# A change to a kernel

A Trainium2 kernel in raw Bass. Each change is traced through the code before it is run; then its result is given, and at the end why.

## The inputs

The reference program's inputs, by name, type and shape:

~~~text
L0_attn_x: float32 [1, 4096, 256]
L0_attn_Wq: float32 [256, 256]
L0_attn_bq: float32 [256]
L0_attn_Wk: float32 [256, 256]
L0_attn_bk: float32 [256]
L0_attn_Wv: float32 [256, 256]
L0_attn_bv: float32 [256]
L0_attn_Wo: float32 [256, 256]
L0_attn_bo: float32 [256]
L0_ffn_w1_w: float32 [1024, 256]
L0_ffn_w1_s: float32 [1024]
L0_ffn_w2_w: float32 [1024, 256]
L0_ffn_w2_s: float32 [1024]
L0_ffn_h1_w: float32 [1024, 1024]
L0_ffn_h1_s: float32 [1024]
L0_ffn_h2_w: float32 [1024, 1024]
L0_ffn_h2_s: float32 [1024]
L0_ffn_w3_w: float32 [256, 1024]
L0_ffn_w3_s: float32 [256]
~~~

## The kernel

This version passes the check below. Parts that the changes do not touch are left out, as marked.

~~~python
import concourse.bass as bass
from concourse import mybir
from contextlib import ExitStack
import numpy as np
F32 = mybir.dt.float32
F32R = mybir.dt.float32r
BF16 = mybir.dt.bfloat16
ACT = mybir.ActivationFunctionType
ALU = mybir.AluOpType
AX = mybir.AxisListType
P = 128
T = 4096
D = 256
DH = D // P
HEADS = 16
HD = D // HEADS
CH = 512
NCH = T // CH
TPC = CH // P
NT = T // P
QUAD = 4
NQUAD = HEADS // QUAD
F = 1024
FK = F // P
VW = HD + 1
VROW = HEADS * VW + (32 - VW)
PARTS = 3
TERMS = [(0, 0), (0, 1), (1, 0), (1, 1), (0, 2), (2, 0)]
SROWS = HD * len(TERMS)
TURN = -1
TURN_LAG = 4
SLACK = 28 * CH
FIRST_EARLY = 3
FIRST_AHEAD = 4
RING_R = 4
RING_K = 3
RING_P = 4
MASKED = -1e30
EPS = 1e-5
def project(nc, block, keep, io, qp_d, kp_d, v_d, front):
    PAIRS = 2
    NU = PAIRS * NCH
    BUFS = 3
    SLOTS = 3
    with ExitStack() as ctx:
        def sb(name, shape, dt=F32):
            return ctx.enter_context(nc.sbuf_tensor("pr_" + name, shape, dt))
        def sem(name):
            return keep.enter_context(nc.semaphore("pr_" + name))
        w = [sb(f"w{a}", [P, DH, D]) for a in "qkv"]
        bias = sb("bias", [P, 2 * PAIRS])
        xt = sb("xt", [P, BUFS, DH, CH])
        cos = sb("cos", [P, BUFS, CH])
        sin = sb("sin", [P, BUFS, CH])
        lin = sb("lin", [P, 2, 2, CH])
        t1 = sb("t1", [P, 2, 2, CH])
        t2 = sb("t2", [P, 2, CH])
        full = sb("full", [P, 2, 2, CH])
        rest = sb("rest", [P, 2, 2, CH])
        parts = sb("parts", [P, SLOTS, PARTS, 2, CH], BF16)
        vals = sb("vals", [P, 2, 2, HEADS, VW])
        main_ps = [ctx.enter_context(nc.psum_tensor(f"pr_main{i}", [P, CH], F32)) for i in range(4)]
# ... lines 63 to 69 stand in the diff
        v_ones = sem("v_ones")
        main_ready = sem("main_ready")
        lin_ready = sem("lin_ready")
        t1_ready = sem("t1_ready")
        t2_ready = sem("t2_ready")
        full_ready = sem("full_ready")
        hi_ready = sem("hi_ready")
        rest_ready = sem("rest_ready")
        mid_ready = sem("mid_ready")
        parts_ready = sem("parts_ready")
        parts_stored = [sem(f"parts_stored{s}") for s in range(SLOTS)]
        v_ready = sem("v_ready")
        v_taken = sem("v_taken")
        v_stored = [sem(f"v_stored{s}") for s in range(2)]
        def load_weight(queue, i, name):
            queue.dma_start(w[i][:, :, :], io[name].rearrange("(c p) o -> p c o", p=P)).then_inc(w_loaded[i], 16)
        def load(queue, n):
            u = n % BUFS
            queue.dma_start(xt[:, u, :, :], io["xT"][n]).then_inc(x_loaded[u], 16)
            queue.dma_start(cos[:, u, :], io["cos"][n]).then_inc(cos_loaded[u], 16)
            queue.dma_start(sin[:, u, :], io["sin"][n]).then_inc(sin_loaded[u], 16)
        @block.tensor
        def _(pe):
            def main(g):
                n, m = divmod(g, PAIRS)
                if m == 0:
                    pe.wait_ge(x_loaded[n % BUFS], 16 * (n // BUFS + 1))
                if n == 0:
                    pe.wait_ge(w_loaded[m], 16)
# ... lines 99 to 104 stand in the diff
                                                start=(c == 0), stop=(c == DH - 1))
                    last.then_inc(main_ready, 1)
            def values(n, i):
                if n == 0 and i == 0:
                    pe.wait_ge(w_loaded[2], 16)
                if n > 0:
                    pe.wait_ge(v_taken, 2 * (n - 1) + i + 1)
                for j in range(2):
                    tile = slice((2 * i + j) * P, (2 * i + j + 1) * P)
                    for c in range(DH):
                        last = nc.tensor.matmul(v_ps[i][:, j, :], xt[:, n % BUFS, c, tile], w[2][:, c, :],
                                                start=(c == 0), stop=(c == DH - 1))
                last.then_inc(v_ready, 1)
            for g in range(NU):
                main(g)
                values(*divmod(g, PAIRS))
        @block.scalar
        def _(act):
            def linear(g):
                m = g % PAIRS
                for half in range(2):
# ... lines 126 to 135 stand in the diff
                else:
                    act.wait_ge(v_stored[i], 32 * n)
                act.wait_ge(v_ready, 2 * n + i + 1)
                nc.scalar.activation(vals[:, i, :, :, 0:HD], v_ps[i][:, :, :].rearrange("p j (h d) -> p j h d", d=HD), ACT.Copy
                                     ).then_inc(v_taken, 1)
            load_weight(act, 0, "WqT")
            act.dma_start(bias[:, :], io["bias"]).then_inc(bias_loaded, 16)
            act.dma_start(cos[:, 0, :], io["cos"][0]).then_inc(cos_loaded[0], 16)
# ... lines 144 to 150 stand in the diff
                    linear(g + 1)
                if g < NU:
                    take_values(*divmod(g, PAIRS))
                    act.wait_ge(full_ready, 2 * g + 2)
                    if g >= SLOTS:
                        act.wait_ge(parts_stored[g % SLOTS], 16 * 2 * (g // SLOTS))
                    nc.scalar.activation(parts[:, g % SLOTS, 0, :, :], full[:, g % 2, :, :], ACT.Copy).then_inc(hi_ready, 1)
                if g >= 1:
                    act.wait_ge(rest_ready, g)
                    nc.scalar.activation(parts[:, (g - 1) % SLOTS, 1, :, :], rest[:, (g - 1) % 2, :, :], ACT.Copy
                                         ).then_inc(mid_ready, 1)
                n, m = divmod(g, PAIRS)
# ... lines 163 to 169 stand in the diff
            nc.gpsimd.memset(vals[:, :, :, :, :], 1.0).then_inc(v_ones, 1)
            nc.gpsimd.memset(front.vq[:, NT * QUAD * VW:], 0.0).then_inc(front.pad_ready, 1)
            for g in range(NU):
                n, m = divmod(g, PAIRS)
                if m == 0:
                    pool.wait_ge(cos_loaded[n % BUFS], 16 * (n // BUFS + 1))
                for half in range(2):
                    pool.wait_ge(lin_ready, 2 * g + half + 1)
                    if g >= 2:
                        pool.wait_ge(full_ready, 2 * (g - 2) + half + 1)
                    nc.gpsimd.tensor_tensor(t1[:, g % 2, half, :], lin[:, g % 2, half, :], cos[:, n % BUFS, :], ALU.mult
                                            ).then_inc(t1_ready, 1)
# ... lines 182 to 199 stand in the diff
                        dve.wait_ge(parts_ready, g - 2)
# ... lines 201 to 207 stand in the diff
                                                ).then_inc(full_ready, 1)
                if 2 <= g:
                    dve.wait_ge(mid_ready, g - 1)
                    nc.vector.tensor_tensor(parts[:, (g - 2) % SLOTS, 2, :, :], rest[:, (g - 2) % 2, :, :],
                                            parts[:, (g - 2) % SLOTS, 1, :, :], ALU.subtract).then_inc(parts_ready, 1)
        @block.sync
        def _(sp):
            sp.dma_start(xt[:, 0, :, :], io["xT"][0]).then_inc(x_loaded[0], 16)
            load_weight(sp, 2, "WvT")
            load_weight(sp, 1, "WkT")
            for dst, src in ((front.ident32, "ident"), (front.mask32, "mask"), (front.causal, "causal")):
                sp.dma_start(dst[:, :], io[src]).then_inc(front.consts_loaded, 16)
            sp.dma_start(front.kst[SROWS:SROWS + PARTS, :, :].rearrange("p h t -> p (h t)").bitcast(F32), io["ones"]).then_inc(front.ones_loaded, 16)
            for g in range(NU):
                n, m = divmod(g, PAIRS)
                early = n - 2
                if 0 <= early < FIRST_EARLY:
                    if m == 0:
                        for slot in range(SLOTS):
                            sp.wait_ge(parts_stored[slot], 16 * 2 * len(range(slot, PAIRS * (early + 1), SLOTS)))
                    front.load_first(sp, qp_d, kp_d, early, range(m, len(TERMS), PAIRS))
                sp.wait_ge(parts_ready, g + 1)
                for half in range(2):
                    sp.dma_start((qp_d, kp_d)[m].rearrange("a (p f) n t -> f p a n t", f=2)[half, :, :, n, :],
                                 parts[:, g % SLOTS, :, half, :]).then_inc(parts_stored[g % SLOTS], 16)
                sp.wait_ge(v_taken, g + 1)
                for j in range(2):
                    sp.dma_start(v_d[:, :, n, 2 * m + j, :].rearrange("q p e -> p q e"),
                                 vals[:, m, j, :, :].rearrange("p (q h) e -> p q (h e)", q=NQUAD)
                                 ).then_inc(v_stored[m], 16)
            for s in range(SLOTS):
# ... lines 239 to 245 stand in the diff
    for quad in range(NQUAD):
        blocks += [(quad, c) for c in (range(NCH) if quad % 2 == 0 else reversed(range(NCH)))]
    units = [(n, i, h, s) for n, (_, c) in enumerate(blocks) for i in range(TPC) for h in range(QUAD) for s in range(c + 1)]
    groups = [(n, j) for n, (_, c) in enumerate(blocks) for j in range(TPC * (c + 1))]
    last_unit = {x[0]: k for k, x in enumerate(units)}
    turn_after = {min(k + TURN_LAG, len(units) - 1): n for n, k in last_unit.items()}
    rows = []
    for k, x in enumerate(units):
        rows.append(x)
        if k in turn_after:
            rows.append((turn_after[k], TURN, 0, 0))
    return blocks, rows, groups
def row_width(c, i, s):
    return CH if s < c else (i + 1) * P
def key_start(c, j):
    return max(0, j * P - c * CH)
def rows_before_keys(blocks, rows, groups):
    turn_at = {n: r for r, (n, i, _, _) in enumerate(rows) if i == TURN}
    size = [QUAD * TPC * (c * CH + (TPC + 1) * P // 2) for _, c in blocks]
    total = sum(size)
    before, r, row_cols, key_cols, start = [], 0, 0, 0, 0
    for n, j in groups:
        c = blocks[n][1]
        for h in range(QUAD):
            if (j, h) == (0, 0):
                start = key_cols
            rise = size[n + 1] if n + 1 < NQUAD * NCH else 0
            lead = size[n] + (key_cols - start) * (rise - size[n]) // size[n]
            if blocks[n][0] not in (0, NQUAD - 1):
                lead = max(size)
            goal = min(total, key_cols + lead + SLACK)
            while r < len(rows) and (row_cols < goal or rows[r][1] == TURN):
                m, i, _, s = rows[r]
                row_cols += 0 if i == TURN else row_width(blocks[m][1], i, s)
                r += 1
            assert r > turn_at[n]
            before.append(r)
            key_cols += CH - key_start(c, j)
    assert r == len(rows)
    return before
def attend(nc, block, keep, io, qp_d, kp_d, v_d, max_d, o_d, front, prep, projected):
    blocks, rows, groups = attend_plan()
    before = rows_before_keys(blocks, rows, groups)
    NB = len(blocks)
    NG = len(groups)
    last_row = {n: r for r, (n, i, _, _) in enumerate(rows) if i != TURN}
    turn_at = {n: r for r, (n, i, _, _) in enumerate(rows) if i == TURN}
    last_group = {n: g for g, (n, _) in enumerate(groups)}
    out_after = {min(g + 1, NG - 1): n for n, g in last_group.items()}
    diagonal_at = [r for r, (n, i, _, s) in enumerate(rows) if i != TURN and s == blocks[n][1]]
    diagonal = {r: k for k, r in enumerate(diagonal_at)}
    MR = PARTS * QUAD * TPC
    PREP_QUAD = NQUAD - 1
    prep_block = blocks.index((PREP_QUAD, NCH - 1))
    rows_done = min(g for g in range(NG) if before[QUAD * g + QUAD - 1] == len(rows))
    with ExitStack() as ctx:
        def sb(name, shape, dt=F32):
            return ctx.enter_context(nc.sbuf_tensor("at_" + name, shape, dt))
        def sem(name):
            return keep.enter_context(nc.semaphore("at_" + name))
        qst = [front.qst, sb("q_stack1", [P, NCH, QUAD, CH], BF16)]
        kst = [front.kst, sb("k_stack1", [P, QUAD, T], BF16)]
        vq = [front.vq, sb("values1", [P, NT * QUAD * VW + 32 - VW])]
        probs = sb("probs", [P, RING_P, QUAD, CH])
        outs = sb("outs", [P, 2, CH])
        ident32, mask32, masked = front.ident32, front.mask32, front.masked
        ident = sb("ident", [P, P], BF16)
        mask = sb("mask", [P, P], BF16)
        causal = front.causal
        segmax = sb("segmax", [P, 2, QUAD * TPC, NCH])
        negmax = sb("negmax", [P, QUAD * TPC])
        maxrest = sb("maxrest", [P, QUAD * TPC])
        maxparts = sb("maxparts", [P, 2, PARTS, QUAD * TPC], BF16)
        maxrows = sb("maxrows", [MR, 2, P], BF16)
        row_ps = [ctx.enter_context(nc.psum_tensor(f"at_row{i}", [P, CH], F32)) for i in range(RING_R)]
        key_ps = [ctx.enter_context(nc.psum_tensor(f"at_key{i}", [P, CH], F32)) for i in range(RING_K)]
        o_ps = ctx.enter_context(nc.psum_tensor("at_o", [P, CH], F32))
        consts_ready = sem("consts_ready")
        pad_ready = sem("pad_ready")
        ones_loaded = [front.ones_loaded, sem("ones_loaded1")]
# ... lines 326 to 340 left out
        def _(pool):
            def load(u, quad):
                q_v = qp_d.rearrange("a (q h d) n t -> a q d h n t", q=NQUAD, d=HD)
                k_v = kp_d.rearrange("a (q h d) n t -> a q d h (n t)", q=NQUAD, d=HD)
                start = 6 if quad == 1 else last_group[(quad - 1) * NCH - 1] + 1
                for r, (qa, ka) in enumerate(TERMS):
                    part = slice(r * HD, (r + 1) * HD)
# ... lines 348 to 354 left out
            for i in range(2):
                pool.wait_ge(*projected[f"v_stored{i}"])
# ... lines 357 to 373 left out
                sp.dma_start(qst[u][SROWS:SROWS + PARTS, c, :, :].rearrange("a h t -> a (h t)"), max_d[n]
                             ).then_inc(max_stored[n % 4], 16)
            def store_out(n):
                quad, c = blocks[n]
                sp.wait_ge(out_taken, n + 1)
                for h in range(QUAD):
                    sp.dma_start(o_d[c, :, quad * QUAD + h, :], outs[32 * h:32 * h + VW, n % 2, :]).then_inc(out_stored[n % 2], 16)
            sp.dma_start(kst[1][SROWS:SROWS + PARTS, :, :].rearrange("p h t -> p (h t)").bitcast(F32), io["ones"]).then_inc(ones_loaded[1], 16)
            for c in range(FIRST_EARLY, FIRST_AHEAD):
                front.load_first(sp, qp_d, kp_d, c)
            done = 0
            for g in range(NG):
                for h in range(QUAD):
                    for r in range(done, before[QUAD * g + h]):
                        n, i, _, _ = rows[r]
                        if i == TURN:
                            store_max(n)
                            if n + FIRST_AHEAD < NCH:
                                front.load_first(sp, qp_d, kp_d, n + FIRST_AHEAD)
                    done = before[QUAD * g + h]
                if g in out_after:
                    n = out_after[g]
                    store_out(n)
                    if n == prep_block:
                        prep.load_consts(sp)
                    if n == prep_block + 1:
                        sp.wait_ge(out_stored[prep_block % 2], 16 * QUAD * (prep_block // 2 + 1))
                        prep.load(sp, 0)
                if g == rows_done:
                    prep.spread(sp, 0)
            prep.store_x1(sp, 0)
        @block.tensor
        def _(pe):
            def row_unit(r):
                n, i, h, s = rows[r]
                if r >= RING_R:
                    pe.wait_ge(rows_taken, r - RING_R + 1)
                bank = row_ps[r % RING_R]
                if i == TURN:
                    if n == 0:
                        pe.wait_ge(consts_ready, 2)
                    pe.wait_ge(maxparts_ready, n + 1)
                    nc.tensor.matmul(bank[0:MR, 0:P], maxparts[:, n % 2, :, :].rearrange("p a r -> p (a r)"), ident[:, :],
                                     start=True, stop=True).then_inc(rows_ready, 1)
                    return
                quad, c = blocks[n]
                u = quad % 2
                w = row_width(c, i, s)
                last = nc.tensor.matmul(bank[:, 0:w], qst[u][0:SROWS, c, h, i * P:(i + 1) * P],
                                        kst[u][0:SROWS, h, s * CH:s * CH + w], start=True, stop=True)
                last.then_inc(rows_ready, 1)
            def key_unit(g, h):
                n, j = groups[g]
                quad, c = blocks[n]
                u = quad % 2
                m = QUAD * g + h
                q0 = key_start(c, j)
                if m >= RING_K:
                    pe.wait_ge(probs_ready, m - RING_K + 1)
                bank = key_ps[m % RING_K]
                last = nc.tensor.matmul(bank[:, q0:CH], kst[u][0:SROWS + PARTS, h, j * P:(j + 1) * P],
                                        qst[u][0:SROWS + PARTS, c, h, q0:CH], start=True, stop=(j < TPC * c))
                if j >= TPC * c:
                    last = nc.tensor.matmul(bank[:, q0:q0 + P], ident[:, :], mask[:, :], start=False, stop=True)
                last.then_inc(keys_ready, 1)
            def values(g):
                n, j = groups[g]
                quad, c = blocks[n]
                u = quad % 2
                q0 = key_start(c, j)
                if j == 0 and n > 0:
                    pe.wait_ge(out_taken, n)
                if j == 0 and n % NCH == 0:
                    pe.wait_ge(values_loaded[quad], 16)
                    if quad == 1:
                        pe.wait_ge(pad_ready, 1)
                pe.wait_ge(probs_ready, QUAD * (g + 1))
                for h in range(QUAD):
                    at = j * QUAD * VW + h * VW
                    last = nc.tensor.matmul(o_ps[32 * h:32 * h + 32, q0:CH], vq[u][:, at:at + 32],
# ... lines 454 to 459 stand in the diff
                for h in range(QUAD):
                    for r in range(done, before[QUAD * g + h]):
                        m, i, head, s = rows[r]
                        if (i, head, s) == (0, 0, 0):
                            quad, c = blocks[m]
                            if quad == 0:
                                pe.wait_ge(first_loaded[c], 12 * 16)
                            elif m % NCH == 0:
                                pe.wait_ge(stacks_loaded[quad], 2 * QUAD * len(TERMS) * 16)
                        row_unit(r)
                    done = before[QUAD * g + h]
                    if (n, j, h) == (0, 0, 0):
                        pe.wait_ge(*projected["v_taken"])
                    if j == 0 and h == 0:
                        if n % NCH == 0 and n < 2 * NCH:
                            pe.wait_ge(ones_loaded[n // NCH], 16)
                        pe.wait_ge(max_stored[n % 4], 16 * (n // 4 + 1))
                    key_unit(g, h)
                if g > 0:
                    values(g - 1)
                i = g - rows_done - 4
                if i == 0:
                    pe.wait_ge(rows_taken, len(rows))
                if 0 <= i < TPC:
                    prep.project(pe, 0, i, row_ps[i // 2])
                if i == 12:
                    prep.turn(pe, 0, row_ps)
            values(NG - 1)
        @block.vector
        def _(dve):
            def segment(r):
                n, i, h, s = rows[r]
                w = row_width(blocks[n][1], i, s)
                dve.wait_ge(rows_ready, r + 1)
                if s == blocks[n][1]:
                    if diagonal[r] >= 2:
                        dve.wait_ge(rows_taken, diagonal_at[diagonal[r] - 2] + 1)
                    nc.vector.tensor_tensor_reduce(out=masked[:, diagonal[r] % 2, 0:w], in0=row_ps[r % RING_R][:, 0:w], in1=causal[:, CH - w:CH],
                                                   scale=1.0, scalar=MASKED, op0=ALU.add, op1=ALU.max,
                                                   accum_out=segmax[:, n % 2, h * TPC + i, s:s + 1]).then_inc(rows_taken, 1)
                    return
                nc.vector.tensor_reduce(segmax[:, n % 2, h * TPC + i, s:s + 1], row_ps[r % RING_R][:, 0:w],
                                        op=ALU.max, axis=AX.X).then_inc(rows_taken, 1)
            def finish(n):
                c = blocks[n][1]
                dve.wait_ge(rows_taken, last_row[n] + 1)
                nc.vector.tensor_reduce(negmax[:, :], segmax[:, n % 2, :, 0:c + 1], op=ALU.max, axis=AX.X, negate=True
                                        ).then_inc(split, 1)
                dve.wait_ge(split, 4 * n + 1)
                nc.vector.tensor_copy(maxparts[:, n % 2, 0, :], negmax[:, :]).then_inc(split, 1)
                dve.wait_ge(split, 4 * n + 2)
                nc.vector.tensor_tensor(maxrest[:, :], negmax[:, :], maxparts[:, n % 2, 0, :], ALU.subtract).then_inc(split, 1)
                dve.wait_ge(split, 4 * n + 3)
                nc.vector.tensor_copy(maxparts[:, n % 2, 1, :], maxrest[:, :]).then_inc(split, 1)
                dve.wait_ge(split, 4 * n + 4)
                nc.vector.tensor_tensor(maxparts[:, n % 2, 2, :], maxrest[:, :], maxparts[:, n % 2, 1, :], ALU.subtract
                                        ).then_inc(maxparts_ready, 1)
            def take_turn(r):
                n = rows[r][0]
                dve.wait_ge(rows_ready, r + 1)
                if n >= 2:
                    dve.wait_ge(max_spilled, 16 * (n - 1))
                nc.vector.tensor_copy(maxrows[:, n % 2, :], row_ps[r % RING_R][0:MR, 0:P]).then_inc(rows_taken, 1)
            dve.wait_ge(front.consts_loaded, 48)
            nc.vector.tensor_copy(ident[:, :], ident32[:, :]).then_inc(consts_ready, 1)
            nc.vector.tensor_copy(mask[:, :], mask32[:, :]).then_inc(consts_ready, 1)
            for r, (n, i, _, _) in enumerate(rows):
                if i == TURN:
                    take_turn(r)
                else:
                    segment(r)
                    if r == last_row[n]:
                        finish(n)
                        if n == NB - 2:
                            prep.invert_den(dve, 0)
            dve.wait_ge(prep.consts_loaded, prep.CONSTS)
            prep.scale(dve, 0)
            dve.wait_ge(prep.filled, 1)
            prep.norm(dve, 0, row_ps)
            for i, (high, low) in enumerate((front.w1, front.w2)):
                dve.wait_ge(prep.w_loaded[i], 16)
                split_weight(dve, high[:, :, :], low[:, :, :], front.w_raw[i][:, :, :], prep.w_split, 2 * i)
                if i == 0:
                    prep.split_x1t(dve, 0, row_ps)
        @block.scalar
        def _(act):
            def take_out(n):
                act.wait_ge(probs_used, last_group[n] + 1)
                if n >= 2:
                    act.wait_ge(out_stored[n % 2], 16 * QUAD * (n // 2))
                nc.scalar.activation(outs[:, n % 2, :], o_ps[:, :], ACT.Copy).then_inc(out_taken, 1)
            for g, (n, j) in enumerate(groups):
                q0 = key_start(blocks[n][1], j)
                if g >= RING_P:
                    act.wait_ge(probs_used, g - RING_P + 1)
# ... lines 555 to 561 stand in the diff
    return dict(probs_used=(probs_used, NG), probs_ready=(probs_ready, QUAD * NG), out_taken=(out_taken, NB),
                out_stored0=(out_stored[0], 16 * QUAD * (NB // 2)), out_stored1=(out_stored[1], 16 * QUAD * (NB // 2)))
class Front:
    def __init__(self, nc, ctx):
        W = DH * F
        STACK = NCH * QUAD * CH // 2
        VALUES = (NT * QUAD * VW + 32 - VW + 7) // 8 * 8
        X1T = 2 * DH * CH
        SMALL = 2 * P + 4 * FK + D + 64
        base = -(-nc.sbuf_base // 32) * 32
        ctx.enter_context(nc.sbuf_tensor("fr_words", [P, 2 * STACK + VALUES + 2 * X1T + SMALL], F32))
        def place(name, at, shape, dt=F32):
            return nc.alloc_sbuf_tensor_at("fr_" + name, shape, dt, offset=base + 4 * at)
        def sem(name):
            return ctx.enter_context(nc.semaphore("fr_" + name))
        self.qst = place("q_stack", 0, [P, NCH, QUAD, CH], BF16)
        self.kst = place("k_stack", STACK, [P, QUAD, T], BF16)
        self.vq = place("values", 2 * STACK, [P, NT * QUAD * VW + 32 - VW])
        self.w1 = [place(f"w1_{a}", k * W, [P, DH, F], F32R) for k, a in enumerate("hl")]
        self.w2 = [place(f"w2_{a}", (2 + k) * W, [P, DH, F], F32R) for k, a in enumerate("hl")]
        self.w_raw = [place("w1_raw", W, [P, DH, F]), place("w2_raw", 3 * W, [P, DH, F])]
        at = 4 * W
        self.o = place("o", at, [P, 2, DH, CH])
        self.x = place("x", at + 2 * DH * CH, [P, 2, TPC, D])
        self.recip = place("recip", at + 2 * DH * CH + 2 * TPC * D, [P, CH])
        self.x1 = place("x1", 2 * STACK, [P, TPC, D])
        self.wo = place("wo", 2 * STACK + TPC * D, [P, DH, D])
        self.h2w_high = place("h2w_h", 0, [P, FK, F], F32R)
        self.h2w_raw = place("h2w_raw", FK * F, [P, FK, F])
        self.h2w_low = place("h2w_l", FK * F, [P, FK, F], F32R)
        at = 2 * STACK + VALUES
        self.x1t = [place(f"x1t{u}", at + u * X1T, [P, 2, DH, CH], F32R) for u in range(2)]
        self.masked = place("masked", at + X1T, [P, 2, CH])
        self.causal = place("causal", at + X1T + 2 * CH, [P, CH])
        self.h2f = [place("h2f_a", at, [P, FK // 2, CH]), place("h2f_b", 2 * STACK, [P, FK // 2, CH])]
        at += 2 * X1T
        self.ident32 = place("ident32", at, [P, P])
        self.mask32 = place("mask32", at + P, [P, P])
        at += 2 * P
        self.s1, self.s2, self.hs = [place(n, at + k * FK, [P, FK]) for k, n in enumerate(("s1", "s2", "hs"))]
        at += 4 * FK
        self.bo = place("bo", at, [P, D])
        at += D
        self.bv = place("bv", at + 56, [P, DH])
        self.stats = place("stats", at, [P, TPC, 6])
        self.mv = place("mv", at + 24, [P, TPC, 2])
        self.var = place("var", at + 32, [P, TPC])
        self.power = place("power", at + 40, [P, TPC])
        self.rstd = place("rstd", at + 48, [P, TPC])
        self.consts_loaded = sem("consts_loaded")
        self.pad_ready = sem("pad_ready")
        self.ones_loaded = sem("ones_loaded")
        self.first_loaded = [sem(f"first_loaded{c}") for c in range(NCH)]
        self.h2_high = sem("h2_high")
        self.h2_ready = sem("h2_ready")
        self.h2w_loaded = sem("h2w_loaded")
        self.h2w_split = sem("h2w_split")
        self.h2_loaded = sem("h2_loaded")
    def h2_part(self, b, c):
        return self.h2[:, 4 * b:4 * b + 4, c * P:(c + 1) * P]
    def split_h2(self, nc, dve, m, c, source):
        src = source[c // 4][:, c % 4, :].rearrange("p (a t) -> p a t", t=P)
        nc.vector.tensor_copy(self.h2_part(0, c), src).then_inc(self.h2_high, 1)
        dve.wait_ge(self.h2_high, m * FK + (c + 1))
        nc.vector.tensor_tensor(self.h2_part(1, c), src, self.h2_part(0, c).bitcast(F32), ALU.subtract).then_inc(self.h2_ready, 1)
    def load_first(self, queue, qp_d, kp_d, c, terms=range(len(TERMS))):
        q_v = qp_d.rearrange("a (q h d) n t -> a q d n h t", q=NQUAD, d=HD)
        k_v = kp_d.rearrange("a (q h d) n t -> a q d n h t", q=NQUAD, d=HD)
        for r in terms:
            qa, ka = TERMS[r]
            part = slice(r * HD, (r + 1) * HD)
            queue.dma_start(self.qst[part, c, :, :], q_v[qa, 0, :, c]).then_inc(self.first_loaded[c], 16)
            queue.dma_start(self.kst[part, :, c * CH:(c + 1) * CH], k_v[ka, 0, :, c]).then_inc(self.first_loaded[c], 16)
def split_weight(dve, high, low, raw, split, done):
    dve.tensor_copy(high, raw).then_inc(split, 1)
    dve.wait_ge(split, done + 1)
    dve.tensor_tensor(low, raw, high.bitcast(F32), ALU.subtract).then_inc(split, 1)
class Prepare:
    def __init__(self, nc, ctx, io, front, o_d, x1_d, den_d):
        def sem(name):
            return ctx.enter_context(nc.semaphore("pp_" + name))
# ... lines 643 to 681 left out
    def load(self, queue, n):
        u, c = n % 2, NCH - 1 - n
        queue.dma_start(self.den[:, u, :], self.o_d[c, HD].rearrange("h (a b) -> (h a) b", b=HEADS * CH // P)
                        ).then_inc(self.den_loaded[u], 16)
        queue.dma_start(self.front.o[:, u, :, :], self.o_d[c, 0:HD].rearrange("(a e) h t -> (e h) a t", a=DH)
# ... lines 687 to 723 left out
    def scale(self, dve, n):
# ... lines 725 to 727 left out
        for a in range(DH):
            self.nc.vector.tensor_tensor(o[:, n % 2, a, :], o[:, n % 2, a, :], self.front.recip[:, :], ALU.mult
                                         ).then_inc(self.scaled, 1)
        for a in range(DH):
            dve.wait_ge(self.scaled, DH * n + a + 1)
            self.nc.vector.tensor_scalar(o[:, n % 2, a, :], o[:, n % 2, a, :], self.front.bv[:, a:a + 1], None, ALU.add
                                         ).then_inc(self.y_ready, 1)
    NORM = 4
    def norm(self, dve, n, banks):
# ... lines 737 to 742 left out
        for i in range(TPC):
            if i % 2 == 0:
                dve.wait_ge(self.proj_ready, 2 * n + i // 2 + 1)
            last = nc.vector.tensor_tensor(x1[:, i, :], banks[i // 2][:, (i % 2) * D:(i % 2 + 1) * D], front.bo[:, :], ALU.add)
        last.then_inc(self.step, 1)
        dve.wait_ge(self.step, n * self.NORM + 1)
        nc.vector.tensor_tensor(x1[:, :, :], x1[:, :, :], front.x[:, u, :, :], ALU.add).then_inc(self.step, 1)
# ... lines 750 to 759 left out
        nc.vector.tensor_scalar(front.var[:, :], mv[:, :, 1], EPS, None, ALU.add).then_inc(self.var_ready, 1)
        dve.wait_ge(self.rstd_ready, n + 1)
        for i in range(TPC):
            nc.vector.tensor_scalar(x1[:, i, :], x1[:, i, :], mv[:, i, 0:1], front.rstd[:, i:i + 1],
                                    ALU.subtract, ALU.mult).then_inc(self.x1_ready, 1)
# ... lines 765 to 772 left out
def widen(nc, block, keep, io, h2_d, front, prep, attended):
    with ExitStack() as ctx:
        def sb(name, shape, dt=F32):
            return ctx.enter_context(nc.sbuf_tensor("wi_" + name, shape, dt))
        def sem(name):
            return keep.enter_context(nc.semaphore("wi_" + name))
# ... lines 779 to 877 left out
        def _(act):
            act.wait_ge(prep.consts_loaded, prep.CONSTS)
            for n in range(NCH):
                for k in range(FK):
                    act.wait_ge(pair_ready, n * FK + (k + 1))
                    nc.scalar.activation(silu[:, k % 2, :], fb[2 * (k % 2)][:, :], ACT.Silu, scale=front.s1[:, k:k + 1]
                                         ).then_inc(silu_ready, 1)
                for k in range(FK):
# ... lines 886 to 888 left out
                    nc.scalar.activation(h2[:, k % 2, :], fb[k % 4][:, :], ACT.Gelu, scale=front.hs[:, k:k + 1]
                                         ).then_inc(hid_taken, 1)
        @block.vector
        def _(dve):
# ... lines 893 to 896 left out
            for n in range(NCH):
                for k in range(FK):
# ... lines 899 to 901 left out
                    nc.vector.scalar_tensor_tensor(out=gated[:, k % 2, :], in0=fb[2 * (k % 2) + 1][:, :],
                                                   scalar=front.s2[:, k:k + 1], in1=silu[:, k % 2, :],
                                                   op0=ALU.mult, op1=ALU.mult).then_inc(pair_taken, 1)
# ... lines 905 to 914 left out
                if n + 1 < NCH:
                    prep.scale(dve, n + 1)
# ... lines 917 to 928 left out
    return dict(hid_ready=(hid_ready, NCH * FK), hid_taken=(hid_taken, NCH * FK))
def narrow(nc, block, keep, io, x1_d, h2_d, out, front, widened):
    with ExitStack() as ctx:
        def sb(name, shape, dt=F32):
            return ctx.enter_context(nc.sbuf_tensor("na_" + name, shape, dt))
        def sem(name):
            return keep.enter_context(nc.semaphore("na_" + name))
# ... lines 936 to 1056 left out
        def _(act):
# ... lines 1058 to 1060 left out
            def body(n, u, prepare, fetch):
                for k in range(FK):
                    act.wait_ge(hid_ready, n * FK + (k + 1 + FK))
                    act.wait_ge(h3_ready, n * FK + (k + 1))
                    nc.scalar.activation(h3f[:, k % 2, :], hb[k % 4][:, :], ACT.Gelu, scale=hs[:, k:k + 1]
# ... lines 1066 to 1068 left out
        def _(dve):
# ... lines 1070 to 1075 left out
            def body(n, u, prepare, fetch):
# ... lines 1077 to 1089 left out
                for i in range(TPC):
                    if i % 2 == 0:
                        dve.wait_ge(y_ready, n * 2 + (i // 2 + 1 + 2))
                    last = nc.vector.tensor_tensor(y[:, i, :], yb[i // 2][:, (i % 2) * D:(i % 2 + 1) * D], s3[:, :],
                                                   ALU.mult)
                last.then_inc(step, 1)
                dve.wait_ge(step, n * NORM + 1)
                nc.vector.tensor_tensor(y[:, :, :], y[:, :, :], x1[:, :, :], ALU.add).then_inc(y_scaled, 1)
# ... lines 1098 to 1107 left out
                nc.vector.tensor_scalar(var[:, :], mv[:, :, 1], EPS, None, ALU.add).then_inc(var_ready, 1)
                dve.wait_ge(rstd_ready, n + 1)
                for i in range(TPC):
                    nc.vector.tensor_scalar(y[:, i, :], y[:, i, :], mv[:, i, 0:1], rstd[:, i:i + 1],
                                            ALU.subtract, ALU.mult).then_inc(out_ready, 1)
            def last_pair(p):
# ... lines 1114 to 1116 left out
                for i in (2 * p, 2 * p + 1):
                    last = nc.vector.tensor_tensor(y[:, i, :], yb[p][:, (i % 2) * D:(i % 2 + 1) * D], s3[:, :], ALU.mult)
                last.then_inc(step, 1)
                dve.wait_ge(step, done + 1)
                nc.vector.tensor_tensor(y[:, pair, :], y[:, pair, :], x1[:, pair, :], ALU.add).then_inc(step, 1)
# ... lines 1122 to 1130 left out
                nc.vector.tensor_scalar(var[:, pair], mv[:, pair, 1], EPS, None, ALU.add).then_inc(var_ready, 1)
                dve.wait_ge(rstd_ready, n + p + 1)
                for i in (2 * p, 2 * p + 1):
                    nc.vector.tensor_scalar(y[:, i, :], y[:, i, :], mv[:, i, 0:1], rstd[:, i:i + 1],
                                            ALU.subtract, ALU.mult).then_inc(out_ready, 1)
# ... lines 1136 to 1142 left out
_SHAPES = {
    "x": [T, D], "xT": [NCH, P, DH, CH], "cos": [NCH, P, CH], "sin": [NCH, P, CH],
    "WqT": [D, D], "WkT": [D, D], "WvT": [D, D], "WoT": [D, D],
    "bias": [P, 2 * DH], "bv": [P, DH], "bo": [D],
# ... lines 1147 to 1150 left out
def build(nc, io, out):
    qp_d = nc.dram_tensor("q_parts", [PARTS, D, NCH, CH], BF16, kind="Internal").ap()
    kp_d = nc.dram_tensor("k_parts", [PARTS, D, NCH, CH], BF16, kind="Internal").ap()
    v_d = nc.dram_tensor("values", [NQUAD, P, NCH, TPC, QUAD * VW], F32, kind="Internal").ap()
# ... lines 1155 to 1159 left out
    with ExitStack() as ctx:
# ... lines 1161 to 1163 left out
        projected = project(nc, block, ctx, io, qp_d, kp_d, v_d, front)
        attended = attend(nc, block, ctx, io, qp_d, kp_d, v_d, max_d, o_d, front, prep, projected)
        widened = widen(nc, block, ctx, io, h2_d, front, prep, attended)
        narrow(nc, block, ctx, io, x1_d, h2_d, out, front, widened)
def shape_constants():
    theta = np.float32(2500.0) ** (np.float32(-2.0) * np.arange(HD // 2, dtype=np.float32) / np.float32(HD))
    angle = np.arange(1, T + 1, dtype=np.float32)[None, :] * np.tile(theta, P // (HD // 2))[:, None]
    tables = {k: f(angle).astype(np.float32).reshape(P, NCH, CH).transpose(1, 0, 2)
              for k, f in (("cos", np.cos), ("sin", np.sin))}
    p = np.arange(P)
    one = np.array([0x3F803F80], np.uint32).view(np.float32)[0]
    return dict(
# ... lines 1176 to 1181 left out
def kernel(**inputs):
# ... lines 1183 to 1188 left out
    def halves(v):
        return v.reshape(HEADS, 2, HD // 2, -1).transpose(1, 0, 2, 3).reshape(D, -1)
    arrays = dict(
# ... lines 1192 to 1194 left out
        bias=np.concatenate([columns(halves(v)) for v in (a["L0_attn_bq"], a["L0_attn_bk"])], axis=1),
        bv=columns(a["L0_attn_bv"].reshape(HEADS, HD).T), bo=a["L0_attn_bo"],
        WqT=halves(a["L0_attn_Wq"]).T, WkT=halves(a["L0_attn_Wk"]).T, WvT=a["L0_attn_Wv"].T, WoT=a["L0_attn_Wo"].T.reshape(HEADS, HD, D).transpose(1, 0, 2).reshape(D, D),
# ... lines 1198 to 1203 left out
    io = {k: nc.dram_tensor("in_" + k, s, F32, kind="ExternalInput").ap() for k, s in _SHAPES.items()}
# ... lines 1205 to 1208 left out
~~~

## The check

Each version is built for the chip and then run in the instruction-level simulator with its race detector on. The run must end, and the outputs must be finite and agree with the reference within bounds. A version can fail by a data race, a semaphore race, a deadlock, NaN or inf, wrong values, a read of memory that it has not written, or a refusal by the build. The simulator fills memory that was never written with NaN and refuses most reads of bytes that still belong to an earlier tile. The race detector takes semaphore waits and drains, with what follows from them, as order. Queue order serves between TensorE's matmuls and transposes, except in the row-tile case below; on another engine it does not order a compute instruction's write after an earlier compute instruction's read, whatever the distance. It also counts as data races, when nothing orders them, two engines on one PSUM bank and 32-partition quadrant, reads included; two matmuls from different row tiles of one tiling mode into one bank and quadrant; and two Pool instructions in which different Q7 cores both read or both write the same 16 partitions, the cores being counted from each operand's start partition. A wait on an engine's compute instruction covers its earlier compute instructions. Most reads of SBUF or PSUM bytes last written under another tensor's name are refused, padding included.

## Change 1, to the kernel above

~~~diff
--- before.py
+++ after.py
@@ -63,7 +63,6 @@
         v_ps = [ctx.enter_context(nc.psum_tensor(f"pr_v{i}", [P, 2, D], F32)) for i in range(2)]
         w_loaded = [sem(f"w{a}_loaded") for a in "qkv"]
         bias_loaded = sem("bias_loaded")
-        bias_ready = sem("bias_ready")
         x_loaded = [sem(f"x_loaded{u}") for u in range(BUFS)]
         cos_loaded = [sem(f"cos_loaded{u}") for u in range(BUFS)]
         sin_loaded = [sem(f"sin_loaded{u}") for u in range(BUFS)]
@@ -99,6 +98,7 @@
                 for half in range(2):
                     if g >= 2:
                         pe.wait_ge(lin_ready, 2 * (g - 2) + half + 1)
+                        pe.wait_ge(t2_ready, 2 * (g - 2) + half + 1)
                     bank = main_ps[2 * (g % 2) + half]
                     for c in range(DH):
                         last = nc.tensor.matmul(bank[:, :], w[m][:, c, half * P:(half + 1) * P], xt[:, n % BUFS, c, :],
@@ -126,10 +126,8 @@
                     act.wait_ge(main_ready, 2 * g + half + 1)
                     if g >= 2:
                         act.wait_ge(t1_ready, 2 * (g - 2) + half + 1)
-                        act.wait_ge(t2_ready, g - 1)
                     nc.scalar.activation(lin[:, g % 2, half, :], main_ps[2 * (g % 2) + half][:, :], ACT.Identity,
-                                         bias=bias[:, 2 * m + half:2 * m + half + 1],
-                                         scale=HD ** -0.5 if m == 0 else 1.0).then_inc(lin_ready, 1)
+                                         bias=bias[:, 2 * m + half:2 * m + half + 1]).then_inc(lin_ready, 1)
             def take_values(n, i):
                 if n == 0:
                     act.wait_ge(v_ones, 1)
@@ -144,7 +142,7 @@
             act.dma_start(sin[:, 0, :], io["sin"][0]).then_inc(sin_loaded[0], 16)
             for n in range(1, BUFS):
                 load(act, n)
-            act.wait_ge(bias_ready, 1)
+            act.wait_ge(bias_loaded, 16)
             linear(0)
             for g in range(NU + 1):
                 if g + 1 < NU:
@@ -163,7 +161,7 @@
                 if m == 1 and 1 <= n and n - 1 + BUFS < NCH:
                     act.wait_ge(v_ready, 2 * n)
                     act.wait_ge(t1_ready, 2 * PAIRS * n)
-                    act.wait_ge(t2_ready, PAIRS * n)
+                    act.wait_ge(t2_ready, 2 * PAIRS * n)
                     load(act, n - 1 + BUFS)
         @block.gpsimd
         def _(pool):
@@ -182,18 +180,18 @@
         @block.vector
         def _(dve):
             dve.wait_ge(bias_loaded, 16)
-            nc.vector.tensor_scalar(bias[:, 0:2], bias[:, 0:2], HD ** -0.5, None, ALU.mult).then_inc(bias_ready, 1)
             for g in range(NU + 2):
                 n, m = divmod(g, PAIRS)
                 if g < NU:
                     if m == 0:
                         dve.wait_ge(sin_loaded[n % BUFS], 16 * (n // BUFS + 1))
-                    dve.wait_ge(lin_ready, 2 * g + 2)
-                    if g >= 1:
-                        dve.wait_ge(full_ready, 2 * g)
-                    nc.vector.tensor_tensor(t2[:, :, :], lin[:, g % 2, :, :],
-                                            sin[:, n % BUFS, :].unsqueeze(1).broadcast_to([P, 2, CH]), ALU.mult
-                                            ).then_inc(t2_ready, 1)
+                    for half in range(2):
+                        dve.wait_ge(lin_ready, 2 * g + half + 1)
+                        if g >= 1:
+                            dve.wait_ge(full_ready, 2 * (g - 1) + 2 - half)
+                        nc.vector.scalar_tensor_tensor(out=t2[:, half, :], in0=main_ps[2 * (g % 2) + half][:, :],
+                                                       scalar=bias[:, 2 * m + half:2 * m + half + 1], in1=sin[:, n % BUFS, :],
+                                                       op0=ALU.add, op1=ALU.mult).then_inc(t2_ready, 1)
                 if 1 <= g <= NU:
                     dve.wait_ge(hi_ready, g)
                     if g >= 3:
@@ -201,7 +199,7 @@
                     nc.vector.tensor_tensor(rest[:, (g - 1) % 2, :, :], full[:, (g - 1) % 2, :, :], parts[:, (g - 1) % SLOTS, 0, :, :],
                                             ALU.subtract).then_inc(rest_ready, 1)
                 if g < NU:
-                    dve.wait_ge(t2_ready, g + 1)
+                    dve.wait_ge(t2_ready, 2 * g + 2)
                     for half, op in enumerate((ALU.subtract, ALU.add)):
                         dve.wait_ge(t1_ready, 2 * g + half + 1)
                         nc.vector.tensor_tensor(full[:, g % 2, half, :], t1[:, g % 2, half, :], t2[:, 1 - half, :], op
@@ -239,7 +237,7 @@
                 sp.wait_ge(parts_stored[s], 16 * 2 * len(range(s, NU, SLOTS)))
             for i in range(2):
                 sp.wait_ge(v_stored[i], 32 * NCH)
-    return dict(lin_ready=(lin_ready, 2 * NU), v_taken=(v_taken, 2 * NCH),
+    return dict(lin_ready=(lin_ready, 2 * NU), t2_ready=(t2_ready, 2 * NU), v_taken=(v_taken, 2 * NCH),
                 v_stored0=(v_stored[0], 32 * NCH), v_stored1=(v_stored[1], 32 * NCH))
 def attend_plan():
     blocks = []
@@ -454,6 +452,7 @@
                                             probs[:, g % RING_P, h, q0:CH], start=(j == 0), stop=(g == last_group[n]))
                 last.then_inc(probs_used, 1)
             pe.wait_ge(*projected["lin_ready"])
+            pe.wait_ge(*projected["t2_ready"])
             pe.wait_ge(front.pad_ready, 1)
             done = 0
             for g, (n, j) in enumerate(groups):
@@ -555,7 +554,7 @@
                 for h in range(QUAD):
                     m = QUAD * g + h
                     act.wait_ge(keys_ready, m + 1)
-                    nc.scalar.activation(probs[:, g % RING_P, h, q0:CH], key_ps[m % RING_K][:, q0:CH], ACT.Exp
+                    nc.scalar.activation(probs[:, g % RING_P, h, q0:CH], key_ps[m % RING_K][:, q0:CH], ACT.Exp, scale=HD ** -0.5
                                          ).then_inc(probs_ready, 1)
                 if g in out_after:
                     take_out(out_after[g])
~~~

### Trace

1. The hunks in order.
 - `bias_ready` is dropped.
 - PE `main(g)` gains a `t2_ready` wait before writing `main_ps[2*(g%2)+half]`.
 - ACT `linear` loses its `t2_ready` wait and the `HD ** -0.5` scale.
 - ACT starts on `bias_loaded`.
 - The reload of slot `(n-1)%3` waits `t2_ready` at `2*PAIRS*n`.
 - DVE loses the in-place bias scaling. `t2` becomes two `scalar_tensor_tensor` instructions reading `main_ps`, `bias` and `sin`.
 - The wait before `full` becomes `2*g+2`.
 - The returned dict gains `t2_ready` at `2*NU`.
 - PE in `attend` waits on it.
 - Exp gets `scale=HD ** -0.5`.

2. Counts on `t2_ready`. NU = 2*8 = 16, with two increments per unit, so the total is 32 = `2 * NU`. Unit g, half h gives value 2g+h+1. PE at g=2 waits 1, then 2; at g=9 it waits 15, 16; at g=15 it waits 27, 28. Each is the increment of unit g-2, same half, which read the same bank, because (g-2)%2 = g%2. Only DVE increments the semaphore, in order, so no wait can be met by a different increment.

3. Is a PSUM bank touched by two engines at once? The Trainium skill's PSUM page makes even a ScalarE read beside a VectorE read of one bank and quadrant a collision. `main_ps[i]` is [P, 512] fp32, exactly 2 KiB, so each tensor has its own bank. For unit g, half h, DVE waits `lin_ready` at `2 * g + half + 1`, the increment on ACT's read of that same bank. The orders are therefore PE write, `main_ready`, ACT read, `lin_ready`, DVE read, `t2_ready`, PE write for g+2. ACT's next read of that bank waits `main_ready` of unit g+2, which lies after that PE write. While DVE reads bank 0, ACT may read bank 1 and PE may write banks 2 and 3. No two engines overlap on one bank.

4. Reuse of `t2`, which has one slot per half. `full` half 0 reads `t2[:, 1]` and `full` half 1 reads `t2[:, 0]`. At g=1, half 0, the wait is `2 * (g - 1) + 2 - half` = 2, the increment of `full(0)` half 1, the reader of `t2[:, 0]`. At half 1 the wait is 1, the increment of `full(0)` half 0. At g=9 the waits are 18 and 17, and at g=15 they are 30 and 29. The crossed index is right. The writes of `t2` at g-1 were already complete before `full(g-1)`, through `t2_ready` at `2 * g + 2` of that trip.

5. Did the old `full_ready` wait at `2 * g` also cover something else? `full[:, g % 2]` is overwritten at g after DVE's `rest` instruction read it at trip g-1. That `rest` sits before `full(g-1)` on DVE, and half 0 still waits `full_ready` 2g, whose increment covers earlier DVE instructions. ACT's read of it into `parts` for unit g-2 is covered by `hi_ready`: at trip g DVE waits g, and the needed value is g-1. Both hazards stay ordered.

6. Removed wait in `linear`. It protected `lin[:, g%2]` from DVE's old read of unit g-2. The printed DVE code no longer reads `lin`; the Pool multiply does, and `act.wait_ge(t1_ready, 2 * (g - 2) + half + 1)` remains. ACT's own earlier write of `lin` is ordered through Pool's `lin_ready` wait and that same `t1_ready`.

7. Bias. ACT issues the DMA and waits `bias_loaded` 16; DVE keeps `dve.wait_ge(bias_loaded, 16)`. Neither engine writes `bias` afterwards, so `bias_ready` ordered nothing that still exists. Both use column `2 * m + half`, hence `lin = main + bias` and `t2 = (main + bias) * sin`, the same linear value in both products.

8. Reload of `sin`. At n=1 ACT waits `t2_ready` 4, covering units 0 and 1, the readers of `sin` slot 0, before `load(act, 3)`. At n=5 it waits 20, covering units 0 to 9. The last load has n=5, since n-1+3 must be below 8. At that point ACT is at g=2n+1 and has already waited `full_ready` 2g+2, so the value 4n is reached and the wait cannot block.

9. Does the new PE wait close a cycle? `main(g+1)` needs `t2(g-1)`. That needs `lin(g-1)`, which ACT issues in trip g-2, and `full(g-2)`. DVE reaches trip g-1 after `rest(g-3)`, for which ACT issues the `hi` copy in trip g-3, before `linear(g-1)`'s successors. At g=1, `main(2)` needs `t2(0)`, which needs only `linear(0)` and the loads. ACT's `linear(2)` in trip 1 follows `hi(0)` of trip 0, which needs `full(0)`, available from DVE trip 0. PE values for `(n, i)` need `v_taken` of the previous block, which ACT issues two units earlier. Followed back from `main(g+1)`, these dependences reach only earlier units.

10. Operand rules. `in0` is the only PSUM tensor input, `in1` is SBUF, the scalar is a [P, 1] fp32 SBUF pointer, and the output is fp32 SBUF. The Trainium skill's PSUM page allows VectorE at most one PSUM tensor input and exempts pointer scalars. All operands start at partition 0, and all but the scalar have 512 columns. The second SBUF tensor input needed for the quadrant hang is absent.

11. Handover to `attend`. `row_ps` is allocated first and can lie on the old `main_ps` banks, whose last reader is now DVE. PE waits `lin_ready` 32 and `t2_ready` 32 before any row matmul. `v_ps` is covered before the first key matmul by `projected["v_taken"]`. Is the reuse of project's SBUF, for instance by `q_stack1`, ordered after DVE's last reads of `bias` and `sin`? DVE waits `t2_ready` 32 at g=15, before it leaves `project`, so those reads have completed. Other engines reach the parts data through `parts_stored`, downstream of `full`, or through PE after the new wait. Lines 326 to 373 are partly left out; no printed line there consumes a changed count.

12. Values. Q is now four times larger because HD = 16 and `HD ** -0.5` = 0.25 exactly. The row maximum comes from the same unscaled products, and `negmax` is added through the ones rows, so the exponent argument is 0.25*(qk - max), as before. Powers of two commute with the bf16 splits and fp32 sums barring extremes. The row path uses the `MASKED` initial value with max, which is unaffected by a positive scale. The key path's mask is also quartered; if it holds -1e30 it becomes -2.5e29 and Exp still gives 0. The `mask` contents are left out. The denominator comes from the same `probs`, so it stays consistent. K never had the scale: the old expression used 1.0 for m=1.

13. Weighing. The riskiest new access is DVE's read of `main_ps` beside ACT and PE. It is closed by `dve.wait_ge(lin_ready, 2 * g + half + 1)` on one side and by `pe.wait_ge(t2_ready, 2 * (g - 2) + half + 1)` with the `attend` wait on the other. The crossed `t2` wait and the moved scale also hold. No fault was found; the forecast is a pass, with the unseen mask constant as the small remaining doubt.

Verdict before the run: it passes the check (chance of passing: 93 in 100).

### Result

The version passed the check. It also gave the right result on a Trainium2 chip.

## Why change 1 passed

A near version failed with a data race:

~~~text
PsumBankConflict: PSUM bank conflict (core 0): Activation READ(pr_main0) and the earlier DVE READ(pr_main0) both use PSUM bank 0, partitions 0-31, and nothing orders them: the earlier instruction is DVE instruction #1 and engine Activation is only synchronized with DVE instructions through #0.
[cut]
~~~

From that version to this one:

~~~diff
--- before.py
+++ after.py
@@ -187,5 +187,5 @@
                         dve.wait_ge(sin_loaded[n % BUFS], 16 * (n // BUFS + 1))
                     for half in range(2):
-                        dve.wait_ge(main_ready, 2 * g + half + 1)
+                        dve.wait_ge(lin_ready, 2 * g + half + 1)
                         if g >= 1:
                             dve.wait_ge(full_ready, 2 * (g - 1) + 2 - half)
~~~

The change makes DVE a second reader of `main_ps`, which ACT also reads in `linear`. By the PSUM page, and by the check's stated rules, two engines on one bank and 32-partition quadrant conflict even when both only read.

Both readers need the same PE result, so waiting on the data alone leaves them free to overlap. The near version did that with `dve.wait_ge(main_ready, 2 * g + half + 1)`. Its message names an Activation READ and a DVE READ of `pr_main0`, with Activation synchronized with DVE only through #0, not #1. The pair is likely the first unit's half 0.

Here `dve.wait_ge(lin_ready, 2 * g + half + 1)` waits on the increment of ACT's read of that very bank, so the order is PE write, ACT read, DVE read. The bank then passes back through `pe.wait_ge(t2_ready, 2 * (g - 2) + half + 1)`: at g=2 this waits 1, then 2, the DVE reads of unit 0. ACT's next read waits `main_ready` of unit g+2, after that PE write.

At the handover PE waits `t2_ready` 32 before the row matmuls. The scale moved into Exp gives 0.25 times the same difference, because the row maximum is built from the same unscaled products.

The trace in hindsight. The forecast was right. Step 3 decided it: it took read against read as a conflict and closed it with the `lin_ready` wait on the same half, the line the near version lacks. Recounted: NU = 16, `t2_ready` ends at 32, PE waits 15 and 16 at g=9 and 27 and 28 at g=15, the crossed `full_ready` waits are 2 and 1 at g=1, and the last reload waits 20 at n=5. Step 12 rested on unprinted `mask` contents, and step 11 on partly omitted lines of `attend`. The pass, with the right result on the chip, settles both doubts for this version.

To carry over. When a change lets a second engine read a PSUM bank and 32-partition quadrant that another engine also reads, check that the two reads are ordered with each other, as here by a wait on the first reader's increment, and not just each after the producer, and that the next writer, including the next phase's, is ordered after the last reader.
